# Attention stage: the row-max PSUM ring takes its depth from a list, and is three banks deep where no sampling runs alongside

A Trainium2 kernel in raw Bass, reviewed for correctness before it was run.

## The reference

~~~python
import numpy as np
import jax
import jax.numpy as jnp
def _softmax(x, axis=-1):
    return jax.nn.softmax(x, axis=axis)
def _gelu(x):
    return jax.nn.gelu(x, approximate=True)
def _silu(x):
    return jax.nn.silu(x)
def _sigmoid(x):
    return jax.nn.sigmoid(x)
def _layernorm(x, axis=-1, eps=1e-5):
    m = jnp.mean(x, axis=axis, keepdims=True)
    v = jnp.var(x, axis=axis, keepdims=True)
    return (x - m) / jnp.sqrt(v + eps)
def _scatter_add(tgt, idx, src, axis=0):
    return tgt.at[idx].add(src)
def _segment_sum(src, seg, n):
    return jax.ops.segment_sum(src, seg, n)
kernel_name = 'mk_conv_attn_hybrid_d2_conv_nhwc256_c996b6'
def setup_inputs(seed: int = 0):
    np.random.seed(seed)
    _w = jnp.asarray
    def _rec_inputs():
        import jax
        import jax.numpy as jnp
        _gk = jax.random.key(seed)
        x = -0.0005207 + 1.001 * jax.random.normal(jax.random.fold_in(_gk, 1), (2, 64, 64, 256), jnp.float32)
        return x
    x = _rec_inputs()
    def _L0_conv_setup():
        import jax, jax.numpy as jnp
        import numpy as np
        from jax import lax
        B, H, W, C, G, K = (2, 64, 64, 256, 8, 9)
        CQ = C // 4
        HC = C // G
        PTS = np.array([[-1, -1], [-1, 0], [-1, 1], [0, -1], [0, 0], [0, 1], [1, -1], [1, 0], [1, 1]], np.float32)
        def _dwconv_nhwc(x, w, b):
            ch = x.shape[-1]
            y = lax.conv_general_dilated(x, w, (1, 1), 'SAME', dimension_numbers=('NHWC', 'HWIO', 'NHWC'), feature_group_count=ch)
            return y + b
        def _pconv_nchw(x, w):
            dc = w.shape[0]
            x1 = lax.conv_general_dilated(x[:, :dc], w, (1, 1), 'SAME', dimension_numbers=('NCHW', 'OIHW', 'NCHW'))
            return jnp.concatenate([x1, x[:, dc:]], axis=1)
        def _flow_warp(x, flow):
            N, Cc, Hh, Ww = x.shape
            Kk = flow.shape[1] // 2
            fl = flow.reshape(N, Kk, 2, Hh, Ww).transpose(0, 3, 4, 1, 2)
            gy, gx = jnp.meshgrid(jnp.arange(Hh, dtype=x.dtype), jnp.arange(Ww, dtype=x.dtype), indexing='ij')
            base = jnp.stack([gx, gy], axis=-1)
            coords = base[None, :, :, None, :] + fl
            cx = jnp.clip(coords[..., 0], 0.0, Ww - 1)
            cy = jnp.clip(coords[..., 1], 0.0, Hh - 1)
            x0 = jnp.floor(cx)
            y0 = jnp.floor(cy)
            wx = (cx - x0).reshape(N, 1, -1)
            wy = (cy - y0).reshape(N, 1, -1)
            x0i = x0.astype(jnp.int32)
            y0i = y0.astype(jnp.int32)
            x1i = jnp.minimum(x0i + 1, Ww - 1)
            y1i = jnp.minimum(y0i + 1, Hh - 1)
            xf = x.reshape(N, Cc, Hh * Ww)
            def gather(yi, xi):
                idx = (yi * Ww + xi).reshape(N, -1)
                return jax.vmap(lambda im, ix: im[:, ix])(xf, idx)
            v00 = gather(y0i, x0i)
            v01 = gather(y0i, x1i)
            v10 = gather(y1i, x0i)
            v11 = gather(y1i, x1i)
            out = v00 * (1 - wx) * (1 - wy) + v01 * wx * (1 - wy) + v10 * (1 - wx) * wy + v11 * wx * wy
            return out.reshape(N, Cc, Hh, Ww, Kk).transpose(0, 1, 4, 2, 3)
        key = jax.random.key(seed)
        ks = jax.random.split(key, 13)
        n = lambda i, shp, s: jax.random.normal(ks[i], shp, jnp.float32) * s
        return {'x': jax.random.normal(ks[0], (B, H, W, C), jnp.float32), 'qkv_w': n(1, (C, 3 * C), C ** (-0.5)), 'qkv_b': n(2, (3 * C,), 0.02), 'dw_w': n(3, (3, 3, 1, 3 * C), 1.0 / 3.0), 'dw_b': n(4, (3 * C,), 0.02), 'off_pconv_w': n(5, (G, CQ, CQ, 3, 3), (CQ * 9) ** (-0.5)), 'off_w': n(6, (G, 2 * K, C), 0.1 * C ** (-0.5)), 'off_b': n(7, (G, 2 * K), 0.1), 'mask_pconv_w': n(8, (CQ, CQ, 3, 3), (CQ * 9) ** (-0.5)), 'mask_w': n(9, (K, C), C ** (-0.5)), 'mask_b': n(10, (K,), 0.02), 'proj_w': n(11, (C, C), C ** (-0.5)), 'proj_b': n(12, (C,), 0.02)}
    _L0_conv_all = _L0_conv_setup()
    _L0_conv_in = {k: v for k, v in _L0_conv_all.items() if k in ('qkv_w', 'qkv_b', 'dw_w', 'dw_b', 'off_pconv_w', 'off_w', 'off_b', 'mask_pconv_w', 'mask_w', 'mask_b', 'proj_w', 'proj_b', )}
    del _L0_conv_all
    def _L1_attn_setup():
        import jax, jax.numpy as jnp
        import numpy as np
        from jax import lax
        NUM_HEADS = 8
        HEAD_DIM = 32
        def conv1d_same(x, w, b):
            y = lax.conv_general_dilated(x, w, window_strides=(1,), padding='SAME', dimension_numbers=('NWC', 'WIO', 'NWC'))
            return y + b
        key = jax.random.key(seed)
        ks = jax.random.split(key, 9)
        B, T, C = (8, 2048, 256)
        K = 3
        s = 1.0 / np.sqrt(K * C)
        return {'x': jax.random.normal(ks[0], (B, T, C), dtype=jnp.float32), 'Wq': jax.random.normal(ks[1], (K, C, C), dtype=jnp.float32) * s, 'bq': jnp.zeros((C,), dtype=jnp.float32), 'Wk': jax.random.normal(ks[2], (K, C, C), dtype=jnp.float32) * s, 'bk': jnp.zeros((C,), dtype=jnp.float32), 'Wv': jax.random.normal(ks[3], (K, C, C), dtype=jnp.float32) * s, 'bv': jnp.zeros((C,), dtype=jnp.float32), 'Wo': jax.random.normal(ks[4], (K, C, C), dtype=jnp.float32) * s, 'bo': jnp.zeros((C,), dtype=jnp.float32)}
    _L1_attn_all = _L1_attn_setup()
    _L1_attn_in = {k: v for k, v in _L1_attn_all.items() if k in ('Wq', 'bq', 'Wk', 'bk', 'Wv', 'bv', 'Wo', 'bo', )}
    del _L1_attn_all
    def _L1_ffn_setup():
        import math
        import jax, jax.numpy as jnp
        import numpy as np
        CAPACITY_FACTOR = 1.25
        key = jax.random.key(seed)
        ks = jax.random.split(key, 5)
        B, L, D, F, E = (8, 8192, 256, 1024, 8)
        h = jax.random.normal(ks[0], (B, L, D), dtype=jnp.float32)
        gate_w = jax.random.normal(ks[1], (D, E), dtype=jnp.float32) * 0.02
        gate_b = jnp.zeros((E,), dtype=jnp.float32)
        w1 = jax.random.normal(ks[2], (E, D, F), dtype=jnp.float32) * (1.0 / math.sqrt(D))
        b1 = jnp.zeros((E, F), dtype=jnp.float32)
        w2 = jax.random.normal(ks[3], (E, F, D), dtype=jnp.float32) * (1.0 / math.sqrt(F))
        b2 = jnp.zeros((E, D), dtype=jnp.float32)
        return {'h': h, 'gate_w': gate_w, 'gate_b': gate_b, 'w1': w1, 'b1': b1, 'w2': w2, 'b2': b2}
    _L1_ffn_all = _L1_ffn_setup()
    _L1_ffn_in = {k: v for k, v in _L1_ffn_all.items() if k in ('gate_w', 'gate_b', 'w1', 'b1', 'w2', 'b2', )}
    del _L1_ffn_all
    return {
        "x": x,
        "L0_conv_qkv_w": _L0_conv_in["qkv_w"],
        "L0_conv_qkv_b": _L0_conv_in["qkv_b"],
        "L0_conv_dw_w": _L0_conv_in["dw_w"],
        "L0_conv_dw_b": _L0_conv_in["dw_b"],
        "L0_conv_off_pconv_w": _L0_conv_in["off_pconv_w"],
        "L0_conv_off_w": _L0_conv_in["off_w"],
        "L0_conv_off_b": _L0_conv_in["off_b"],
        "L0_conv_mask_pconv_w": _L0_conv_in["mask_pconv_w"],
        "L0_conv_mask_w": _L0_conv_in["mask_w"],
        "L0_conv_mask_b": _L0_conv_in["mask_b"],
        "L0_conv_proj_w": _L0_conv_in["proj_w"],
        "L0_conv_proj_b": _L0_conv_in["proj_b"],
        "L1_attn_Wq": _L1_attn_in["Wq"],
        "L1_attn_bq": _L1_attn_in["bq"],
        "L1_attn_Wk": _L1_attn_in["Wk"],
        "L1_attn_bk": _L1_attn_in["bk"],
        "L1_attn_Wv": _L1_attn_in["Wv"],
        "L1_attn_bv": _L1_attn_in["bv"],
        "L1_attn_Wo": _L1_attn_in["Wo"],
        "L1_attn_bo": _L1_attn_in["bo"],
        "L1_ffn_gate_w": _L1_ffn_in["gate_w"],
        "L1_ffn_gate_b": _L1_ffn_in["gate_b"],
        "L1_ffn_w1": _L1_ffn_in["w1"],
        "L1_ffn_b1": _L1_ffn_in["b1"],
        "L1_ffn_w2": _L1_ffn_in["w2"],
        "L1_ffn_b2": _L1_ffn_in["b2"],
    }
def reference(x, L0_conv_qkv_w, L0_conv_qkv_b, L0_conv_dw_w, L0_conv_dw_b, L0_conv_off_pconv_w, L0_conv_off_w, L0_conv_off_b, L0_conv_mask_pconv_w, L0_conv_mask_w, L0_conv_mask_b, L0_conv_proj_w, L0_conv_proj_b, L1_attn_Wq, L1_attn_bq, L1_attn_Wk, L1_attn_bk, L1_attn_Wv, L1_attn_bv, L1_attn_Wo, L1_attn_bo, L1_ffn_gate_w, L1_ffn_gate_b, L1_ffn_w1, L1_ffn_b1, L1_ffn_w2, L1_ffn_b2):
    import jax
    import jax.numpy as jnp
    def _L0_conv_ref(x, qkv_w, qkv_b, dw_w, dw_b, off_pconv_w, off_w, off_b, mask_pconv_w, mask_w, mask_b, proj_w, proj_b):
        import jax, jax.numpy as jnp
        import numpy as np
        from jax import lax
        B, H, W, C, G, K = (2, 64, 64, 256, 8, 9)
        CQ = C // 4
        HC = C // G
        PTS = np.array([[-1, -1], [-1, 0], [-1, 1], [0, -1], [0, 0], [0, 1], [1, -1], [1, 0], [1, 1]], np.float32)
        def _dwconv_nhwc(x, w, b):
            ch = x.shape[-1]
            y = lax.conv_general_dilated(x, w, (1, 1), 'SAME', dimension_numbers=('NHWC', 'HWIO', 'NHWC'), feature_group_count=ch)
            return y + b
        def _pconv_nchw(x, w):
            dc = w.shape[0]
            x1 = lax.conv_general_dilated(x[:, :dc], w, (1, 1), 'SAME', dimension_numbers=('NCHW', 'OIHW', 'NCHW'))
            return jnp.concatenate([x1, x[:, dc:]], axis=1)
        def _flow_warp(x, flow):
            N, Cc, Hh, Ww = x.shape
            Kk = flow.shape[1] // 2
            fl = flow.reshape(N, Kk, 2, Hh, Ww).transpose(0, 3, 4, 1, 2)
            gy, gx = jnp.meshgrid(jnp.arange(Hh, dtype=x.dtype), jnp.arange(Ww, dtype=x.dtype), indexing='ij')
            base = jnp.stack([gx, gy], axis=-1)
            coords = base[None, :, :, None, :] + fl
            cx = jnp.clip(coords[..., 0], 0.0, Ww - 1)
            cy = jnp.clip(coords[..., 1], 0.0, Hh - 1)
            x0 = jnp.floor(cx)
            y0 = jnp.floor(cy)
            wx = (cx - x0).reshape(N, 1, -1)
            wy = (cy - y0).reshape(N, 1, -1)
            x0i = x0.astype(jnp.int32)
            y0i = y0.astype(jnp.int32)
            x1i = jnp.minimum(x0i + 1, Ww - 1)
            y1i = jnp.minimum(y0i + 1, Hh - 1)
            xf = x.reshape(N, Cc, Hh * Ww)
            def gather(yi, xi):
                idx = (yi * Ww + xi).reshape(N, -1)
                return jax.vmap(lambda im, ix: im[:, ix])(xf, idx)
            v00 = gather(y0i, x0i)
            v01 = gather(y0i, x1i)
            v10 = gather(y1i, x0i)
            v11 = gather(y1i, x1i)
            out = v00 * (1 - wx) * (1 - wy) + v01 * wx * (1 - wy) + v10 * (1 - wx) * wy + v11 * wx * wy
            return out.reshape(N, Cc, Hh, Ww, Kk).transpose(0, 1, 4, 2, 3)
        Bb, Hh, Ww, Cc = x.shape
        P = Hh * Ww
        scale = HC ** (-0.5)
        qkv = x @ qkv_w + qkv_b
        qkv = _dwconv_nhwc(qkv, dw_w, dw_b)
        q = qkv[..., :Cc]
        k_map = jnp.transpose(qkv[..., Cc:2 * Cc], (0, 3, 1, 2))
        v_map = jnp.transpose(qkv[..., 2 * Cc:], (0, 3, 1, 2))
        q_nchw = jnp.transpose(q, (0, 3, 1, 2))
        xm = _pconv_nchw(q_nchw, mask_pconv_w)
        mask = jnp.einsum('bchw,oc->bohw', xm, mask_w) + mask_b[None, :, None, None]
        base = jnp.asarray(np.stack([(PTS * (2 * g + 1)).reshape(-1) for g in range(G)], axis=0))
        k_list, v_list = ([], [])
        for g in range(G):
            xo = _pconv_nchw(q_nchw, off_pconv_w[g])
            off = jnp.einsum('bchw,oc->bohw', xo, off_w[g]) + off_b[g][None, :, None, None] + base[g][None, :, None, None]
            sl = slice(g * HC, (g + 1) * HC)
            k_list.append(_flow_warp(k_map[:, sl], off) * mask[:, None])
            v_list.append(_flow_warp(v_map[:, sl], off) * mask[:, None])
        def arrange(lst):
            t = jnp.stack(lst, axis=0).transpose(1, 0, 4, 5, 3, 2)
            return t.reshape(Bb, G, P, K, HC)
        k = arrange(k_list)
        v = arrange(v_list)
        qh = q.reshape(Bb, Hh, Ww, G, HC).transpose(0, 3, 1, 2, 4).reshape(Bb, G, P, HC) * scale
        attn = jnp.einsum('bgpc,bgpkc->bgpk', qh, k)
        attn = jax.nn.softmax(attn, axis=-1)
        out = jnp.einsum('bgpk,bgpkc->bgpc', attn, v)
        out = out.transpose(0, 2, 1, 3).reshape(Bb, Hh, Ww, Cc)
        return out @ proj_w + proj_b
    def _L1_attn_ref(x, Wq, bq, Wk, bk, Wv, bv, Wo, bo):
        import jax, jax.numpy as jnp
        import numpy as np
        from jax import lax
        NUM_HEADS = 8
        HEAD_DIM = 32
        def conv1d_same(x, w, b):
            y = lax.conv_general_dilated(x, w, window_strides=(1,), padding='SAME', dimension_numbers=('NWC', 'WIO', 'NWC'))
            return y + b
        B, T, C = x.shape
        q = conv1d_same(x, Wq, bq)
        k = conv1d_same(x, Wk, bk)
        v = conv1d_same(x, Wv, bv)
        def split(t):
            return t.reshape(B, T, NUM_HEADS, HEAD_DIM).transpose(0, 2, 1, 3)
        q, k, v = (split(q), split(k), split(v))
        scale = 1.0 / jnp.sqrt(jnp.float32(HEAD_DIM))
        logits = jnp.einsum('bhqd,bhkd->bhqk', q, k) * scale
        attn = jax.nn.softmax(logits, axis=-1)
        ctx = jnp.einsum('bhqk,bhkd->bhqd', attn, v)
        ctx = ctx.transpose(0, 2, 1, 3).reshape(B, T, C)
        out = x + conv1d_same(ctx, Wo, bo)
        return out
    def _L1_ffn_ref(h, gate_w, gate_b, w1, b1, w2, b2):
        import math
        import jax, jax.numpy as jnp
        import numpy as np
        CAPACITY_FACTOR = 1.25
        B, L, D = h.shape
        E = gate_w.shape[1]
        T = B * L
        C = max(1, math.ceil(CAPACITY_FACTOR * T / E))
        x = h.reshape(T, D)
        logits = x @ gate_w + gate_b
        probs = jax.nn.softmax(logits, axis=-1)
        idx = jnp.argmax(probs, axis=-1)
        prb = jnp.take_along_axis(probs, idx[:, None], axis=1)[:, 0]
        one_hot = jax.nn.one_hot(idx, E, dtype=jnp.float32)
        pos = (jnp.cumsum(one_hot, axis=0) * one_hot).sum(-1).astype(jnp.int32) - 1
        kept = pos < C
        pos_safe = jnp.where(kept, pos, C)
        buf = jnp.zeros((E, C, D), dtype=h.dtype).at[idx, pos_safe].set(x, mode='drop')
        hmid = jax.nn.relu(jnp.einsum('ecd,edf->ecf', buf, w1) + b1[:, None, :])
        ybuf = jnp.einsum('ecf,efd->ecd', hmid, w2) + b2[:, None, :]
        pos_g = jnp.minimum(pos, C - 1)
        y_tok = ybuf[idx, pos_g] * (prb * kept)[:, None]
        y = y_tok.reshape(B, L, D)
        y = jnp.nan_to_num(y, nan=0.0, posinf=10000.0, neginf=-10000.0)
        return y
    def _gn(v, G=32, eps=1e-5):
        B_, H_, W_, C_ = v.shape
        g = v.reshape(B_, H_, W_, G, C_ // G)
        m = jnp.mean(g, axis=(1, 2, 4), keepdims=True)
        s = jnp.var(g, axis=(1, 2, 4), keepdims=True)
        return ((g - m) / jnp.sqrt(s + eps)).reshape(v.shape)
    def _ln_c(v, eps=1e-6):
        m = jnp.mean(v, axis=-1, keepdims=True)
        s = jnp.var(v, axis=-1, keepdims=True)
        return (v - m) / jnp.sqrt(s + eps)
    def _ln_t(v, eps=1e-5):
        m = jnp.mean(v, axis=-1, keepdims=True)
        s = jnp.var(v, axis=-1, keepdims=True)
        return (v - m) / jnp.sqrt(s + eps)
    def _to_tokens(v):
        B_, H_, W_, C_ = v.shape
        return v.reshape(B_, H_ * W_, C_)
    def _from_tokens(t, like):
        return t.reshape(like.shape)
    x = x + _L0_conv_ref(_gn(x), L0_conv_qkv_w, L0_conv_qkv_b, L0_conv_dw_w, L0_conv_dw_b, L0_conv_off_pconv_w, L0_conv_off_w, L0_conv_off_b, L0_conv_mask_pconv_w, L0_conv_mask_w, L0_conv_mask_b, L0_conv_proj_w, L0_conv_proj_b)
    t = _to_tokens(x)
    t = t + _L1_attn_ref(_ln_t(t), L1_attn_Wq, L1_attn_bq, L1_attn_Wk, L1_attn_bk, L1_attn_Wv, L1_attn_bv, L1_attn_Wo, L1_attn_bo)
    t = t + _L1_ffn_ref(_ln_t(t), L1_ffn_gate_w, L1_ffn_gate_b, L1_ffn_w1, L1_ffn_b1, L1_ffn_w2, L1_ffn_b2)
    x = _from_tokens(t, x)
    return x
_drawn_inputs = setup_inputs
def setup_inputs(seed=0):
    import zlib
    import numpy as np
    out = dict(_drawn_inputs(seed))
    spreads = {'L1_attn_bq': (0.0, 2.0),
     'L1_attn_bk': (0.0, 2.0),
     'L1_attn_bv': (0.0, 0.1),
     'L1_attn_bo': (0.0, 0.1),
     'L1_ffn_gate_b': (0.0, 0.1),
     'L1_ffn_b1': (0.0, 0.8),
     'L1_ffn_b2': (0.0, 0.8)}
    factors = {'L0_conv_proj_b': 2.818}
    for name, (base, spread) in spreads.items():
        noise = np.random.default_rng([zlib.crc32(name.encode()), seed]).standard_normal(out[name].shape)
        drawn = base * np.exp(spread * noise) if base else spread * noise
        out[name] = jnp.asarray(drawn.astype(out[name].dtype))
    for name, factor in factors.items():
        out[name] = (out[name] * factor).astype(out[name].dtype)
    return out
~~~

## The kernel before

This version passed the check below.

Parts that the change does not touch are left out, as marked.

~~~python
from contextlib import ExitStack
import concourse.bass as bass
from concourse import mybir
F32 = mybir.dt.float32
F32R = mybir.dt.float32r
U32 = mybir.dt.uint32
ALU = mybir.AluOpType
ACT = mybir.ActivationFunctionType
AX_X = mybir.AxisListType.X
P = 128
B, H, W, C = 2, 64, 64, 256
N = H * W
CH = C // P
TILES = N // P
G, K, HC = 8, 9, C // 8
CQ = C // 4
TAPS = 9
SAMPLES = G * K
OFFS = 2 * SAMPLES + K
PW = W + 2
PADDED = (H + 2) * PW
KVPAD = N + P
KVWIN = P + W + 1
MT = 3 * C // P
CHUNK = 512
CHUNKS = N // CHUNK
HEADS, HD = 8, 32
QB = 1024
QBS = N // QB
BLOCKS = N // P
ROWS = 3 * HD + 2
STEPS_A = HEADS * QBS
NORM = 5
P_SLOTS, LAG = 3, 2
E, F, CAP = 8, 4 * C, 5 * B * N // (4 * 8)
ROUND = float(2 ** 23)
HALF = 15
REC = 5 * SAMPLES
# ... lines 39 to 56 left out
class Room:
    def __init__(self, nc, stack, stage):
        self.nc, self.stack, self.stage = nc, stack, stage
    def sb(self, name, shape, dt=F32):
        return self.stack.enter_context(self.nc.sbuf_tensor(f"{self.stage}_{name}", shape, dt))
    def ps(self, name, shape, dt=F32):
        return self.stack.enter_context(self.nc.psum_tensor(f"{self.stage}_{name}", shape, dt))
    def sem(self, name):
        sem = self.nc.alloc_semaphore(name=f"{self.stage}_{name}")
        self.stack.sems.append(sem)
        return sem
def prepare_weights(nc, stack, block, d, s, keep, offset_w):
# ... lines 69 to 71 left out
    FILLS = 16
# ... lines 73 to 109 left out
def stage_maps(nc, d, s, keep, offset_w):
    with Stage(nc) as stack:
# ... lines 112 to 143 left out
        Q_COPIES = (3, 1)
        LEFT = 2
        ROWS_V = H - LEFT * CHUNK // W
        PER = MT * CHUNKS
        DVE_STEPS = CH * CHUNKS + 7 + MT * (TAPS - 1)
# ... lines 149 to 188 left out
        def _(pe):
            pe.wait_ge(wts, 80)
            pe.wait_ge(diag_made, MT * TAPS)
            with pe.Fori(0, B) as b:
# ... lines 193 to 207 left out
                for i in range(PER):
                    m, c = divmod(i, CHUNKS)
                    if c == 0 and m >= 2:
                        depthwise(m - 2)
                    pe.wait_ge(pad_full, PER * b + max(i - 3, 0))
                    for h in range(CH):
                        mm = pe.matmul(ps[i % 4][:, :], w[:, h, m * P:(m + 1) * P],
# ... lines 215 to 255 left out
        def _(dve):
            dve.wait_ge(wts, 80)
            dve.wait_ge(edges, 4)
            with dve.Fori(0, B) as b:
# ... lines 260 to 273 left out
                dve.wait_ge(grp_var, b + 1)
                dve.tensor_scalar(veps[:, :], ps_g[:, CH:2 * CH], 1e-5, None, ALU.add).then_inc(var_ready, 1)
                dve.wait_ge(std_ready, b + 1)
                t.link(dve.reciprocal(rstd[:, :], std[:, :]))
# ... lines 278 to 304 left out
class Tables:
# ... lines 306 to 348 left out
    def multiply(self, pe, i, u):
# ... lines 350 to 362 left out
        for c in range(4):
            pe.wait_ge(self.kv_act if c < 2 else self.kv_dve, 4 * i + (2 * u if u else 0))
            at = (c // 2) * W + c % 2
            for m in range(2 * CH):
                mm = pe.transpose(self.ps_kv[c][:, m * P:(m + 1) * P], self.kvwin[u][:, m, at:at + P], self.keep.ident[:, :])
            mm.then_inc(self.kv_mm, 1)
    def corner(self, u, c):
        return (self.rows[u][:, :, c, :, :].rearrange("p g a c -> p a g c"),
                self.ps_kv[c][:, :].rearrange("p (a g c) -> p a g c", a=2, g=G))
    def copy_out(self, act, i, u):
# ... lines 373 to 402 left out
    def records(self, dve, i):
        CALC = 9
# ... lines 405 to 407 left out
        t.link(dve.tensor_tensor(self.pos[:, :, :], self.off[:, :, 0:2 * SAMPLES], self.grid[:, bass.ds(2 * i, 2), :], ALU.add))
        t.link(dve.tensor_scalar(self.pos[:, :, :], self.pos[:, :, :], 0.0, float(W - 1), ALU.max, ALU.min))
        t.link(dve.tensor_scalar(self.low[:, :, :], self.pos[:, :, :], ROUND, -ROUND, ALU.add, ALU.add))
        t.link(dve.tensor_tensor(self.tmp[:, :, :], self.low[:, :, :], self.pos[:, :, :], ALU.is_gt))
# ... lines 412 to 431 left out
def stage_tables(nc, d, s, keep, offset_w, b):
    with Stage(nc) as stack:
        ta = Tables(nc, stack, d, s, keep, offset_w, b)
        block = stack.enter_context(nc.Block())
        TURNS = TILES // 2
# ... lines 437 to 465 left out
class Sampling:
# ... lines 467 to 503 left out
    def ps_in_one_bank(self, r):
        ps = r.ps("sums", [P, 512])
        self.ps_sum = [ps[:, i * P:(i + 1) * P] for i in range(2)]
        self.ps_proj = ps[:, C:2 * C]
    def load_constants(self, sp):
        sp.dma_start(self.proj_w[:, :, :], self.d["proj_w"].rearrange("(h p) n -> p h n", p=P)).then_inc(self.const_in, 16)
# ... lines 510 to 529 left out
    def gather(self, pool, n, turn, u, g):
        if g == 0:
            pool.wait_ge(self.tile_in[u], 32 * turn + 32)
        pool.wait_ge(self.values_made, G * n + g + 1)
        pool.sem_inc(self.slots_free, 1)
        for k in range(K):
            pool.indirect_dma_start(
                out=self.slot[g][:, k, :, :, :].rearrange("p c a n -> p (c a n)"), out_offset=None,
                in_=self.s["table"][self.b].rearrange("t p (g n) -> (t p g) n", g=G),
                in_offset=bass.IndirectOffsetOnAxis(ap=self.rec[u][:, g * K + k:g * K + k + 1].bitcast(U32), axis=0),
            ).then_inc(self.gathered[g], 16)
    def begin(self, dve):
        dve.wait_ge(self.const_in, 32)
        dve.sem_inc(self.values_made, G)
    def tally(self, dve, n):
        return Tally(dve, self.chain, self.STEPS * n)
    def tile_start(self, dve, t, n, turn, u):
        dve.wait_ge(self.tile_in[u], 32 * turn + 32)
# ... lines 548 to 557 left out
    def scores(self, dve, t, n, g):
        k = self.slot[g][:, :, :, 0, :].rearrange("p k c n -> p (k c) n")
        dve.wait_ge(self.chain, t.base + t.n)
        t.inc(dve.tensor_reduce(self.dots[g // 4][:, g % 4, :, :].rearrange("p k c -> p (k c)"), k, AX_X, ALU.add))
    def logits(self, dve, t, n, i):
        dots = self.dots[i][:, :, :, :].rearrange("p g k c -> p (g k) c")
        dve.wait_ge(self.chain, t.base + t.n)
        t.link(dve.tensor_tensor(dots, dots, self.corner[i][:, :, :, :].rearrange("p k y x -> p k (y x)"), ALU.mult))
        t.link(dve.tensor_reduce(self.logit[i][:, :, :].rearrange("p g k -> p (g k)"), dots, AX_X, ALU.add))
        t.link(dve.tensor_reduce(self.top[i][:, :], self.logit[i][:, :, :], AX_X, ALU.max))
        dve.tensor_tensor(self.logit[i][:, :, :], self.logit[i][:, :, :],
                          self.top[i][:, :].unsqueeze(2).to_broadcast([P, 4, K]), ALU.subtract).then_inc(self.logits_made, 1)
    def weights(self, dve, t, n, i):
        dve.wait_ge(self.probs_made, 2 * n + i + 1)
        t.link(dve.tensor_reduce(self.total[i][:, :], self.prob[i][:, :, :], AX_X, ALU.add))
        t.link(dve.reciprocal(self.share[i][:, :], self.total[i][:, :]))
        t.link(dve.tensor_tensor(self.prob[i][:, :, :], self.prob[i][:, :, :],
# ... lines 575 to 578 left out
    def piece(self, dve, t, n, turn, u, slot):
        i, m = divmod(slot, HALF)
        if i > 1:
            return
        if slot == 0:
            self.tile_start(dve, t, n, turn, u)
# ... lines 585 to 618 left out
    def pe_begin(self, pe):
        pe.wait_ge(self.const_in, 32)
        pe.sem_inc(self.values_summed, 1)
    def sum_values(self, pe, n, i, part, parts):
        if part == 0:
            pe.wait_ge(self.values_made, G * n + 4 * i + 4 + G)
            if i == 0:
                pe.wait_ge(self.x1_made, n)
            else:
                pe.wait_ge(self.outT_made, 2 * n + 1)
        step = 4 * K // parts
# ... lines 630 to 639 left out
def stage_sample(nc, d, s, keep, offset_w, b, tables):
    with Stage(nc) as stack:
# ... lines 642 to 645 left out
        PAIRS = TILES // 2
# ... lines 647 to 709 left out
def stage_project(nc, d, s, keep, b):
    with Stage(nc) as stack:
# ... lines 712 to 720 left out
        vT = [r.sb(f"vT{i}", [P, QB]) for i in range(2)]
        va = [r.sb(f"va{i}", [P, 4, QB // P, 2 * HD]) for i in range(2)]
        norm = Norm(r, TILES)
        ps_c = [r.ps(f"c{i}", [P, QB]) for i in range(2)]
        ps_h = [r.ps(f"ps_h{i}", [P, 512]) for i in range(2)]
        ps_v = [r.ps(f"ps_v{i}", [P, 512]) for i in range(2)]
        consts, x_in, edges = r.sem("consts"), r.sem("x_in"), r.sem("edges")
        h_made, hT_mm, hT_made, base_made, base_out = (r.sem(n) for n in ("hm", "hTmm", "hTm", "bm", "bo"))
# ... lines 729 to 733 left out
        STEPS = 6
        @block.sync
        def _(sp):
# ... lines 737 to 744 left out
            with sp.Fori(0, QBS) as c:
                for k in range(4):
                    sp.wait_ge(lo_made, 4 * c + k + 1)
                    u, m = k % 2, k % 2
                    if k < 2:
                        dst = s["q"][b].rearrange("(h q) r n -> h q r n", q=QBS)[4 * m:4 * m + 4, bass.ds(c, 1)]\
                            .rearrange("h q r n -> (h q) r n")
                        order = (hi, hi, lo)
                    else:
                        dst = s["k"][b, 4 * m:4 * m + 4, :, bass.ds(c * QB, QB)]
                        order = (hi, lo, hi)
                    for j, part in enumerate(order):
                        sp.dma_start(dst[:, j * HD:(j + 1) * HD, :], part[u][:, :].bitcast(F32)).then_inc(parts_out[u], 16)
                for m in range(CH):
                    sp.wait_ge(va_made, 4 * c + 2 * m + 2)
                    sp.dma_start(s["v"][b, 4 * m:4 * m + 4, :, bass.ds(c * QB // P * 2 * HD, QB // P * 2 * HD)]
                                 .rearrange("h p n -> p h n"), va[m][:, :, :, :].rearrange("p h k n -> p h (k n)"))\
                        .then_inc(va_out[m], 16)
# ... lines 763 to 773 left out
        def _(pe):
# ... lines 775 to 784 left out
            def turn_v(c, m):
                pe.wait_ge(act_got, STEPS * c + 4 + m + 1)
                for j in range(2):
                    pe.wait_ge(va_made, 4 * c + max(2 * m + j - 1, 0))
                    for i in range(4):
                        mm = pe.transpose(ps_v[j][:, i * P:(i + 1) * P], vT[m][:, (4 * j + i) * P:(4 * j + i + 1) * P],
                                          keep.ident[:, :])
                    mm.then_inc(vT_mm, 1)
            with pe.Fori(0, QBS) as c:
                for k in range(STEPS):
                    kind, m = divmod(k, 2)
                    pe.wait_ge(act_got, STEPS * c + max(k - 1, 0))
                    if k >= 2:
                        pe.wait_ge(lo_made, 4 * c + k - 1)
                    for half in range(QB // CHUNK):
                        for j in range(3 * CH):
                            tap, ch = divmod(j, CH)
                            mm = pe.matmul(ps_c[k % 2][:, half * CHUNK:(half + 1) * CHUNK], w[:, kind, tap, ch, m * P:(m + 1) * P],
                                           hT[:, ch, bass.ds(c * QB + half * CHUNK + tap, CHUNK)],
                                           start=(j == 0), stop=(j == 3 * CH - 1))
                    mm.then_inc(conv_mm, 1)
# ... lines 806 to 808 left out
        def _(act):
# ... lines 810 to 816 left out
            with act.Fori(0, QBS) as c:
                for k in range(STEPS):
                    kind, m = divmod(k, 2)
                    act.wait_ge(conv_mm, STEPS * c + k + 1)
                    if kind < 2:
                        act.wait_ge(parts_out[k % 2], 96 * c + 48 * kind)
                        out = hi[k % 2][:, :]
                    else:
                        act.wait_ge(vT_mm, 4 * c)
                        out = vT[m][:, :]
                    act.activation(out, ps_c[k % 2][:, :], ACT.Identity, bias=wb[:, kind, m:m + 1]).then_inc(act_got, 1)
        @block.vector
        def _(dve):
# ... lines 830 to 843 left out
            with dve.Fori(0, QBS) as c:
# ... lines 845 to 851 left out
                for m in range(CH):
                    dve.wait_ge(va_out[m], 16 * c)
                    for j in range(2):
                        dve.wait_ge(vT_mm, 4 * c + 2 * m + j + 1)
                        dve.tensor_copy(va[m][:, :, 4 * j:4 * j + 4, 0:HD].rearrange("p h k n -> p k h n"),
                                        ps_v[j][:, :].rearrange("p (k h n) -> p k h n", k=4, h=4)).then_inc(va_made, 1)
class Norm:
    def __init__(self, r, tiles):
        self.tiles = tiles
        self.stats = r.sb("stats", [P, tiles, 6])
        self.mean, self.diff, self.var, self.std, self.rstd = (r.sb(n, [P, tiles]) for n in ("mean", "diff", "var", "std", "rstd"))
        self.chain, self.var_made, self.std_made = r.sem("chain"), r.sem("var_made"), r.sem("std_made")
        self.steps = tiles + 6
    def dve(self, dve, x, eps):
        t = Tally(dve, self.chain)
        for i in range(self.tiles):
            t.inc(dve.bn_stats(self.stats[:, i, :], x[:, i, :]))
        dve.wait_ge(self.chain, self.tiles)
        even, odd = self.stats[:, :, 0:3], self.stats[:, :, 3:6]
        t.link(dve.tensor_tensor(self.diff[:, :], even[:, :, 1], odd[:, :, 1], ALU.subtract))
        t.link(dve.scalar_tensor_tensor(out=self.mean[:, :], in0=self.diff[:, :], scalar=0.5, in1=odd[:, :, 1],
                                        op0=ALU.mult, op1=ALU.add))
        t.link(dve.tensor_tensor(self.var[:, :], even[:, :, 2], odd[:, :, 2], ALU.add))
        t.link(dve.scalar_tensor_tensor(out=self.diff[:, :], in0=self.diff[:, :], scalar=float(C) / 4, in1=self.diff[:, :],
                                        op0=ALU.mult, op1=ALU.mult))
        t.link(dve.tensor_tensor(self.var[:, :], self.var[:, :], self.diff[:, :], ALU.add))
        dve.tensor_scalar(self.var[:, :], self.var[:, :], 1.0 / C, eps, ALU.mult, ALU.add).then_inc(self.var_made, 1)
        dve.wait_ge(self.std_made, 1)
        t.link(dve.reciprocal(self.rstd[:, :], self.std[:, :]))
        assert t.n == self.steps
    def act(self, act):
        act.wait_ge(self.var_made, 1)
        act.activation(self.std[:, :], self.var[:, :], ACT.Sqrt).then_inc(self.std_made, 1)
class Attention:
    def __init__(self, nc, stack, s, keep, b):
        r = Room(nc, stack, f"a{b}")
        self.s, self.keep, self.b = s, keep, b
        self.k = [r.sb(f"k{i}", [ROWS, N], F32R) for i in range(2)]
        self.q = [r.sb(f"q{i}", [ROWS, QB], F32R) for i in range(2)]
        self.v = [r.sb(f"v{i}", [P, N // P, 2 * HD]) for i in range(2)]
        self.p = [r.sb(f"p{i}", [P, QB]) for i in range(P_SLOTS)]
        self.chunk_max = r.sb("chunk_max", [P, QB // P, CHUNKS])
        self.row_max = r.sb("row_max", [P, QB // P])
        self.shift = r.sb("shift", [P, QB // P, 2], F32R)
        self.sums = r.sb("sums", [P, CHUNK])
        self.inv = r.sb("inv", [P, CHUNK])
        self.ctx = [r.sb(f"ctx{i}", [HD, QB]) for i in range(2)]
        self.k_in = [r.sem(f"k_in{i}") for i in range(2)]
        self.q_in = [r.sem(f"q_in{i}") for i in range(2)]
        self.ones, self.s_mm, self.exped, self.p_used = r.sem("ones"), r.sem("s_mm"), r.sem("exped"), r.sem("p_used")
        self.max_mm, self.max_got, self.shift_made, self.shift_in = (r.sem(n) for n in ("mmm", "mg", "sm", "si"))
        self.ctx_got, self.ctx_made = r.sem("cg"), r.sem("cm")
        self.ctx_out = [r.sem(f"ctx_out{i}") for i in range(2)]
        self.chain = r.sem("chain")
    def load_q(self, sp, n, u):
        sp.dma_start(self.q[u][0:3 * HD, :].bitcast(F32), self.s["q"][self.b, bass.ds(n, 1)].rearrange("a r n -> (a r) n"))\
            .then_inc(self.q_in[u], 16)
    def load_kv(self, sp, h, par):
        sp.dma_start(self.k[par][0:3 * HD, :].bitcast(F32), self.s["k"][self.b, bass.ds(h, 1)].rearrange("a r n -> (a r) n"))\
            .then_inc(self.k_in[par], 16)
        sp.dma_start(self.v[par][:, :, :].rearrange("p k n -> p (k n)"), self.s["v"][self.b, bass.ds(h, 1)]
                     .rearrange("a p n -> (a p) n")).then_inc(self.k_in[par], 16)
    def first_loads(self, sp):
        self.load_kv(sp, 0, 0)
        self.load_q(sp, 0, 0)
        self.load_q(sp, 1, 1)
    def kv_step(self, sp, h, n, par, last):
        sp.wait_ge(self.p_used, BLOCKS * n + P_SLOTS)
        self.load_kv(sp, h if last else h + 1, 1 - par)
    def sync_step(self, sp, h, n, j, last):
        u = j % 2
        sp.wait_ge(self.s_mm, BLOCKS * n + BLOCKS)
        self.load_q(sp, n if last and j >= 2 else n + 2, u)
        sp.wait_ge(self.ctx_made, n + 1)
        sp.dma_start(self.s["ctx"][self.b, bass.ds(h, 1), :, j * QB:(j + 1) * QB].rearrange("a r n -> (a r) n"),
                     self.ctx[u][:, :]).then_inc(self.ctx_out[u], 16)
    def end_sync(self, sp):
        for u in range(2):
            sp.wait_ge(self.ctx_out[u], 16 * STEPS_A // 2)
            sp.wait_ge(self.q_in[u], 16 * (STEPS_A // 2 + 1))
        sp.wait_ge(self.k_in[0], 32 * 5)
        sp.wait_ge(self.k_in[1], 32 * 4)
    def set_ones(self, pool):
        for k in self.k:
            pool.memset(k[3 * HD:ROWS, :].bitcast(F32), 1.0).then_inc(self.ones, 1)
    def pe_begin(self, pe):
        pe.wait_ge(self.ones, 2)
        pe.wait_ge(self.q_in[0], 16)
        pe.wait_ge(self.k_in[0], 32)
        pe.sem_inc(self.p_used, P_SLOTS)
    def max_chunks(self, pe, base, q, k, a, b):
        for c in range(a, b):
            t, j = divmod(c, CHUNKS)
            pe.wait_ge(self.max_got, base + c + 1)
            pe.matmul(self.ps_max[c % 2], q[0:3 * HD, t * P:(t + 1) * P], k[0:3 * HD, j * CHUNK:(j + 1) * CHUNK],
                      start=True, stop=True).then_inc(self.max_mm, 1)
    def turn_shift(self, pe, base, n):
        pe.wait_ge(self.shift_made, n + 1)
        for j in range(2):
            c = 64 + j
            pe.wait_ge(self.max_got, base + c + 1)
            for i in range(4):
                mm = pe.transpose(self.ps_max[j][0:2, i * P:(i + 1) * P], self.shift[:, 4 * j + i, :].bitcast(F32),
                                  self.keep.ident[:, :])
            mm.then_inc(self.max_mm, 1)
    def weigh(self, pe, n, k, q, kb):
        if kb == 0:
            pe.wait_ge(self.shift_in, n + 1)
        pe.wait_ge(self.exped, BLOCKS * n + kb + 1)
        for i in range(2):
            mm = pe.matmul(self.ps_s[kb % 2][:, i * CHUNK:(i + 1) * CHUNK], k[:, kb * P:(kb + 1) * P],
                           q[:, i * CHUNK:(i + 1) * CHUNK], start=True, stop=True)
        mm.then_inc(self.s_mm, 1)
    def sum_block(self, pe, n, v, kb):
        if kb == 0:
            pe.wait_ge(self.ctx_got, n)
        pe.wait_ge(self.exped, BLOCKS * n + kb + 3)
        for i in range(2):
            mm = pe.matmul(self.ps_ctx[i * 2 * HD:(i + 1) * 2 * HD, :], v[:, kb, :], self.p[kb % P_SLOTS][:, i * CHUNK:(i + 1) * CHUNK],
                           start=(kb == 0), stop=(kb == BLOCKS - 1))
        mm.then_inc(self.p_used, 1)
    def next_waits(self, pe, hp, par, j):
        pe.wait_ge(self.q_in[1 - j % 2], self.q_count(hp, par, j))
        if j == 3:
            pe.wait_ge(self.k_in[1 - par], 32 * hp + 32 * (1 + par))
    def q_count(self, hp, par, j):
        return 16 * (4 * hp + 2 * par + (j + 1) // 2 + 1)
    def act_begin(self, act):
        act.sem_inc(self.exped, 2)
    def exp_block(self, act, n, kb):
        act.wait_ge(self.s_mm, BLOCKS * n + kb + 1)
        act.wait_ge(self.p_used, BLOCKS * n + kb + 1)
        act.activation(self.p[kb % P_SLOTS][:, :], self.ps_s[kb % 2], ACT.Exp, scale=float(HD) ** -0.5).then_inc(self.exped, 1)
    def copy_sums(self, act, n):
        act.wait_ge(self.p_used, BLOCKS * n + BLOCKS + P_SLOTS)
        act.wait_ge(self.ctx_made, n)
        act.activation(self.sums[:, :], self.ps_ctx, ACT.Copy).then_inc(self.ctx_got, 1)
    def dve_begin(self, dve):
        dve.sem_inc(self.max_got, 2)
    def max_got_chunks(self, dve, base, a, b):
        for c in range(a, b):
            t, j = divmod(c, CHUNKS)
            dve.wait_ge(self.max_mm, base + c + 1)
            dve.tensor_reduce(self.chunk_max[:, t, j:j + 1], self.ps_max[c % 2], AX_X, ALU.max).then_inc(self.max_got, 1)
    def make_shift(self, dve, base, t):
        dve.wait_ge(self.max_got, base + 66)
        t.link(dve.tensor_reduce(self.row_max[:, :], self.chunk_max[:, :, :], AX_X, ALU.max))
        t.link(dve.tensor_scalar(self.shift[:, :, 0], self.row_max[:, :], -1.0, None, ALU.mult))
        dve.scalar_tensor_tensor(out=self.shift[:, :, 1], in0=self.row_max[:, :], scalar=-1.0,
                                 in1=self.shift[:, :, 0].bitcast(F32), op0=ALU.mult, op1=ALU.subtract).then_inc(self.shift_made, 1)
    def place_shift(self, dve, base, q):
        for j in range(2):
            dve.wait_ge(self.max_mm, base + 65 + j)
            dve.tensor_copy(q[3 * HD:ROWS, j * CHUNK:(j + 1) * CHUNK], self.ps_max[j][0:2, :]).then_inc(self.max_got, 1)
        dve.wait_ge(self.max_got, base + 68)
        dve.sem_inc(self.shift_in, 1)
    def normalize_piece(self, dve, n, u, turns, piece, t):
        step = CHUNK // (NORM - 1)
        if piece == 0:
            dve.wait_ge(self.ctx_got, n + 1)
        if piece < NORM - 1:
            at = slice(piece * step, (piece + 1) * step)
            t.inc(dve.reciprocal(self.inv[:, at], self.sums[:, at]))
            return
        dve.wait_ge(self.chain, t.base + t.n)
        dve.wait_ge(self.ctx_out[u], turns)
        for i in range(2):
            lo = 2 * HD * i
            t.link(dve.tensor_tensor(self.ctx[u][:, i * CHUNK:(i + 1) * CHUNK], self.sums[lo:lo + HD, :],
                                    self.inv[lo + HD:lo + 2 * HD, :], ALU.mult))
        dve.sem_inc(self.ctx_made, 1)
def chunks_by(kb, sampling):
    if not sampling:
        return 2 * kb if kb <= NORM else min(64, 2 * NORM + (64 - 2 * NORM) * (kb - NORM) // (28 - NORM))
    return min(64, 2 * (kb + sum(kb > slot for slot in (9, HALF + 9))))
def stage_attention(nc, d, s, keep, b, sample=None):
    with Stage(nc) as stack:
        at = Attention(nc, stack, s, keep, b)
        r = Room(nc, stack, f"at{b}")
        at.ps_s = [r.ps(f"s{i}", [P, QB])[:, :] for i in range(2)]
        at.ps_max = [r.ps(f"max{i}", [P, CHUNK])[:, :] for i in range(2)]
        at.ps_ctx = r.ps("ctx", [P, CHUNK])[:, :]
        sa = None
        if sample is not None:
            sa = Sampling(nc, stack, d, s, keep, sample)
            sa.ps_in_one_bank(r)
        block = stack.enter_context(nc.Block())
        PARTS = 12
        FIRST = HALF + 1
        LAST = TILES - 1
        TURN = BLOCKS if sa else 29
        LINKS = NORM + 3
        def chunks(kb):
            return (chunks_by(kb - 1, sa is not None), chunks_by(kb, sa is not None)) if kb else (0, 0)
        @block.sync
        def _(sp):
            at.first_loads(sp)
            if sa:
                sa.load_constants(sp)
                for u in range(2):
                    sa.load_tile(sp, u, u)
                    sa.load_x(sp, u, u)
            def pair(hp, first, last):
                for par in range(2):
                    for j in range(4):
                        n, u = 8 * hp + 4 * par + j, j % 2
                        ends = last and par == 1
                        if j == 0:
                            at.kv_step(sp, 2 * hp + par, n, par, ends)
                        if sa and not (first and par == 0 and j == 0):
                            sa.store_tile(sp, n - 1, 1 - u)
                            if not (ends and j == 3):
                                sa.load_x(sp, n + 1, 1 - u)
                        if sa and not (ends and j >= 2):
                            sa.reload(sp, n, u)
                        at.sync_step(sp, 2 * hp + par, n, j, ends)
            pair(0, True, False)
            with sp.Fori(1, HEADS // 2 - 1) as hp:
                pair(hp, False, False)
            pair(HEADS // 2 - 1, False, True)
            at.end_sync(sp)
            if sa:
                sa.store_tile(sp, LAST, LAST % 2)
                sa.wait_stores(sp)
        @block.gpsimd
        def _(pool):
# ... lines 1078 to 1084 left out
        def _(pe):
# ... lines 1086 to 1097 left out
            def pair(hp, first):
                for par in range(2):
                    for j in range(4):
                        u, n = j % 2, 8 * hp + 4 * par + j
                        base = 66 * (n + 1)
                        nq, nk = at.q[1 - u], at.k[par if j < 3 else 1 - par]
                        for kb in range(BLOCKS):
                            done, upto = chunks(kb)
# ... lines 1106 to 1151 left out
        def _(dve):
# ... lines 1153 to 1159 left out
            def step(i, u, n, first):
# ... lines 1161 to 1174 left out
                if first:
                    for _ in range(LINKS - 2):
                        dve.sem_inc(at.chain, 1)
                        t.n += 1
                assert t.n == LINKS and (not sa or ts.n == sa.STEPS), (t.n, ts.n)
# ... lines 1180 to 1189 left out
def stage_mix(nc, d, s, keep, b):
    with Stage(nc) as stack:
        r = Room(nc, stack, f"x{b}")
        SLOTS = 4
        ctx = r.sb("ctx", [P, CH, N + 2])
        w = r.sb("w", [P, 3, CH, C])
        x = r.sb("x", [P, TILES, C])
        oT = [r.sb(f"oT{i}", [P, CH, CHUNK]) for i in range(2)]
        h = [r.sb(f"h{i}", [P, C]) for i in range(SLOTS)]
        hT = [r.sb(f"hT{i}", [P, CH, P]) for i in range(2)]
        gw = r.sb("gw", [P, CH, E])
        gb = r.sb("gb", [P, E])
        norm = Norm(r, TILES)
        ps_o = [r.ps(f"ps_o{i}", [P, 512]) for i in range(2)]
        ps_t = [r.ps(f"ps_t{i}", [P, 512]) for i in range(2)]
        ps_h = [r.ps(f"ps_h{i}", [P, 512]) for i in range(2)]
        ps_g = r.ps("ps_g", [P, TILES * E])
        ctx_in, consts, x_in, edges = r.sem("ctx_in"), r.sem("consts"), r.sem("x_in"), r.sem("edges")
        o_mm, oT_made, t_mm, t_made, t_out = (r.sem(n) for n in ("o_mm", "oT_made", "t_mm", "t_made", "t_out"))
# ... lines 1209 to 1211 left out
        TURNS = TILES // SLOTS
# ... lines 1213 to 1235 left out
        def _(pe):
# ... lines 1237 to 1239 left out
            with pe.Fori(0, CHUNKS // 2) as i:
                for u in range(2):
                    c = 2 * i + u
                    pe.wait_ge(oT_made, 2 * c)
                    for m in range(CH):
                        for j in range(3 * CH):
                            tap, ch = divmod(j, CH)
                            mm = pe.matmul(ps_o[m][:, :], w[:, tap, ch, m * P:(m + 1) * P],
                                           ctx[:, ch, bass.ds(2 * i * CHUNK + u * CHUNK + tap, CHUNK)],
                                           start=(j == 0), stop=(j == 3 * CH - 1))
                        mm.then_inc(o_mm, 1)
# ... lines 1251 to 1313 left out
def stage_route(nc, d, s, keep):
    with Stage(nc) as stack:
        r = Room(nc, stack, "r")
        ALL = B * TILES
# ... lines 1318 to 1323 left out
        to_row = r.sb("to_row", [P, ALL], U32)
        ps_rank, ps_each = r.ps("ps_rank", [P, 512]), r.ps("ps_each", [P, 512])
        consts, h_in, chain = r.sem("consts"), r.sem("h_in"), r.sem("chain")
        less, exped, hot_made, counted, rows_made, sent = (r.sem(n) for n in ("less", "exped", "hot", "counted", "rows", "sent"))
# ... lines 1328 to 1346 left out
        def _(dve):
            t = Tally(dve, chain)
            def tokens(v):
                return v[:, :].unsqueeze(2).to_broadcast([P, ALL, E])
            def experts(v):
                return v[:, :].unsqueeze(1).to_broadcast([P, ALL, E])
            def tt(out, a, b, op):
                t.link(dve.tensor_tensor(out, a, b, op))
            gate = keep.gate[:, :, :]
            dve.wait_ge(consts, 64)
            t.link(dve.tensor_reduce(top[:, :], gate, AX_X, ALU.max))
            tt(hot[:, :, :], gate, tokens(top), ALU.is_equal)
            tt(hot[:, :, :], hot[:, :, :], experts(prio), ALU.mult)
            t.link(dve.tensor_reduce(best[:, :], hot[:, :, :], AX_X, ALU.max))
            tt(rank[:, :, :], hot[:, :, :], tokens(best), ALU.is_equal)
            dve.tensor_copy(hot[:, :, :], rank[:, :, :]).then_inc(hot_made, 1)
            dve.tensor_tensor(exps[:, :, :], gate, tokens(top), ALU.subtract).then_inc(less, 1)
            dve.wait_ge(exped, 1)
            t.link(dve.tensor_reduce(total[:, :], exps[:, :, :], AX_X, ALU.add))
            t.link(dve.reciprocal(prob[:, :], total[:, :]))
            dve.wait_ge(counted, 1)
# ... lines 1368 to 1378 left out
            tt(src[:, :, :], src[:, :, :], hot[:, :, :], ALU.mult)
            t.link(dve.tensor_reduce(place[:, :], src[:, :, :], AX_X, ALU.add))
            tt(hot[:, :, :], hot[:, :, :], experts(first), ALU.mult)
            t.link(dve.tensor_reduce(expert[:, :], hot[:, :, :], AX_X, ALU.add))
            t.link(dve.tensor_scalar(kept[:, :], place[:, :], float(CAP), None, ALU.is_lt))
            tt(keep.answer_w[:, :], prob[:, :], kept[:, :], ALU.mult)
            t.link(dve.tensor_scalar(work[:, :, 0], kept[:, :], -float(2 * E * CAP), float(2 * E * CAP), ALU.mult, ALU.add))
            t.link(dve.tensor_scalar(place[:, :], place[:, :], float(CAP - 1), None, ALU.min))
            tt(row[:, :], expert[:, :], place[:, :], ALU.add)
            t.link(dve.tensor_copy(keep.answer_row[:, :], row[:, :]))
            dve.tensor_tensor(to_row[:, :], row[:, :], work[:, :, 0], ALU.add).then_inc(rows_made, 1)
        @block.gpsimd
        def _(pool):
            pool.wait_ge(rows_made, 1)
            pool.wait_ge(h_in, 16)
            for t in range(ALL):
                pool.indirect_dma_start(
                    out=s["buf"], out_offset=bass.IndirectOffsetOnAxis(ap=to_row[:, t:t + 1], axis=0),
                    in_=h[:, t, :], in_offset=None, bounds_check=E * CAP - 1, oob_is_err=False).then_inc(sent, 16)
            pool.wait_ge(sent, 16 * ALL)
def stage_experts(nc, d, s, keep):
    with Stage(nc) as stack:
        r = Room(nc, stack, "e")
        RT = CAP // P
        FT = F // P
        PIECES = [(a, min(a + CHUNK, CAP)) for a in range(0, CAP, CHUNK)]
# ... lines 1405 to 1411 left out
        y = [r.sb(f"y{i}", [P, RT, C]) for i in range(2)]
        ps_x = [r.ps(f"ps_x{i}", [P, 512]) for i in range(2)]
        ps_m = [r.ps(f"ps_m{i}", [P, 512]) for i in range(4)]
        ps_y = [r.ps(f"ps_y{i}", [P, 512]) for i in range(2)]
        in_sem = [r.sem(f"in{i}") for i in range(2)]
        xT_mm, xT_made, m_mm, m_made, y_mm, y_made = (r.sem(n) for n in ("xT_mm", "xT_made", "m_mm", "m_made", "y_mm", "y_made"))
        y_out = [r.sem(f"y_out{i}") for i in range(2)]
        block = stack.enter_context(nc.Block())
        LOADS = 5 * 16
        XS, MS = RT, FT * len(PIECES)
        TWO = E // 2
# ... lines 1423 to 1447 left out
        def _(pe):
            with pe.Fori(0, TWO) as i:
                for u in range(2):
                    e = 2 * i + u
                    pe.wait_ge(in_sem[u], LOADS * (i + 1))
                    for k in range(XS):
                        pe.wait_ge(xT_made, XS * e + max(k - 1, 0))
                        for h in range(CH):
                            mm = pe.transpose(ps_x[k % 2][:, h * P:(h + 1) * P], x[u][:, k, h * P:(h + 1) * P], keep.ident[:, :])
                        mm.then_inc(xT_mm, 1)
                    pe.wait_ge(xT_made, XS * e + XS)
                    for k in range(MS):
                        m, (a, z) = k // len(PIECES), PIECES[k % len(PIECES)]
                        pe.wait_ge(m_made, MS * e + max(k - 3, 0))
                        for h in range(CH):
                            mm = pe.matmul(ps_m[k % 4][:, 0:z - a], w1[u][:, h, m * P:(m + 1) * P], xT[:, h, a:z],
# ... lines 1464 to 1466 left out
                    for k in range(RT):
                        pe.wait_ge(y_made, RT * e + max(k - 1, 0))
                        for m in range(FT):
                            mm = pe.matmul(ps_y[k % 2][:, 0:C], mid[:, m, k * P:(k + 1) * P], w2[u][:, m, :],
# ... lines 1471 to 1473 left out
        def _(act):
            with act.Fori(0, TWO) as i:
                for u in range(2):
# ... lines 1477 to 1484 left out
                    for k in range(MS):
                        m, (a, z) = k // len(PIECES), PIECES[k % len(PIECES)]
                        act.wait_ge(m_mm, MS * e + k + 1)
                        act.activation(mid[:, m, a:z], ps_m[k % 4][:, 0:z - a], ACT.Relu, bias=b1[u][:, m:m + 1]).then_inc(m_made, 1)
# ... lines 1489 to 1498 left out
def stage_combine(nc, d, s, keep, out):
    with Stage(nc) as stack:
        r = Room(nc, stack, "c")
        GT = 8
        GROUPS = B * TILES // GT
# ... lines 1504 to 1520 left out
        def _(pool):
            for t in range(B * TILES):
                pool.indirect_dma_start(out=y[:, t, :], out_offset=None, in_=s["y"],
                                        in_offset=bass.IndirectOffsetOnAxis(ap=keep.answer_row[:, t:t + 1], axis=0))\
                    .then_inc(got[t // GT], 16)
# ... lines 1526 to 1558 left out
def scratch(nc):
    def dram(name, shape, dt=F32):
        return nc.dram_tensor(f"s_{name}", shape, dt).ap()
    return {
        "dwq": dram("dwq", [B, 4, P, (H + 2) * W]),
        "dwkv": dram("dwkv", [B, 2 * CH, P, KVPAD]),
        "rec": dram("rec", [B, TILES, P, REC]),
        "qpix": dram("qpix", [B, TILES, P, C]),
        "base": dram("base", [B, TILES, P, C]),
        "q": dram("q", [B, STEPS_A, 3 * HD, QB]),
        "k": dram("k", [B, HEADS, 3 * HD, N]),
        "v": dram("v", [B, HEADS, P, N // P * 2 * HD]),
        "ctx": dram("ctx", [B, HEADS, HD, N]),
        "t2": dram("t2", [B, TILES, P, C]),
        "h2": dram("h2", [B, TILES, P, C]),
# ... lines 1574 to 1577 left out
    }
def build(nc, d, out, upto=None, s=None):
    s = s or scratch(nc)
    with ExitStack() as stack:
# ... lines 1582 to 1607 left out
def lay_out(inputs):
# ... lines 1609 to 1615 left out
    io = {
# ... lines 1617 to 1627 left out
        "gcol": np.tile(np.repeat(np.arange(G), K), (P, 1)).astype(f),
# ... lines 1629 to 1644 left out
        "prio": np.tile(E - np.arange(E), (P, 1)).astype(f),
        "first": np.tile(CAP * np.arange(E), (P, 1)).astype(f),
# ... lines 1647 to 1650 left out
def kernel(**inputs):
# ... lines 1652 to 1657 left out
    for name, a in lay_out(inputs).items():
        arrays[f"in_{name}"] = a
        d[name] = nc.dram_tensor(f"in_{name}", a.shape, mb.dt.from_np(a.dtype), kind="ExternalInput").ap()
    out = nc.dram_tensor("out", [B, N, C], F32, kind="ExternalOutput").ap()
# ... lines 1662 to 1665 left out
~~~

## The change

The row-max pass of the attention stage alternates TensorE score chunks and VectorE max reductions over two PSUM banks. In the attention stage that does not carry the sampling work, one PSUM bank is idle, so the ring becomes three deep there and TensorE may run one chunk further ahead of VectorE. A helper, `max_bank`, picks the bank from the chunk index. The starting credit and the two VectorE waits on `max_got` are written in terms of the ring's length, so the same code serves both depths.

~~~diff
--- before.py
+++ after.py
@@ -902,8 +902,10 @@
         self.max_mm, self.max_got, self.shift_made, self.shift_in = (r.sem(n) for n in ("mmm", "mg", "sm", "si"))
         self.ctx_got, self.ctx_made = r.sem("cg"), r.sem("cm")
         self.ctx_out = [r.sem(f"ctx_out{i}") for i in range(2)]
         self.chain = r.sem("chain")
+    def max_bank(self, c):
+        return self.ps_max[c % len(self.ps_max)]
     def load_q(self, sp, n, u):
         sp.dma_start(self.q[u][0:3 * HD, :].bitcast(F32), self.s["q"][self.b, bass.ds(n, 1)].rearrange("a r n -> (a r) n"))\
             .then_inc(self.q_in[u], 16)
     def load_kv(self, sp, h, par):
@@ -942,17 +944,17 @@
     def max_chunks(self, pe, base, q, k, a, b):
         for c in range(a, b):
             t, j = divmod(c, CHUNKS)
             pe.wait_ge(self.max_got, base + c + 1)
-            pe.matmul(self.ps_max[c % 2], q[0:3 * HD, t * P:(t + 1) * P], k[0:3 * HD, j * CHUNK:(j + 1) * CHUNK],
+            pe.matmul(self.max_bank(c), q[0:3 * HD, t * P:(t + 1) * P], k[0:3 * HD, j * CHUNK:(j + 1) * CHUNK],
                       start=True, stop=True).then_inc(self.max_mm, 1)
     def turn_shift(self, pe, base, n):
         pe.wait_ge(self.shift_made, n + 1)
         for j in range(2):
             c = 64 + j
             pe.wait_ge(self.max_got, base + c + 1)
             for i in range(4):
-                mm = pe.transpose(self.ps_max[j][0:2, i * P:(i + 1) * P], self.shift[:, 4 * j + i, :].bitcast(F32),
+                mm = pe.transpose(self.max_bank(c)[0:2, i * P:(i + 1) * P], self.shift[:, 4 * j + i, :].bitcast(F32),
                                   self.keep.ident[:, :])
             mm.then_inc(self.max_mm, 1)
     def weigh(self, pe, n, k, q, kb):
         if kb == 0:
@@ -986,25 +988,25 @@
         act.wait_ge(self.p_used, BLOCKS * n + BLOCKS + P_SLOTS)
         act.wait_ge(self.ctx_made, n)
         act.activation(self.sums[:, :], self.ps_ctx, ACT.Copy).then_inc(self.ctx_got, 1)
     def dve_begin(self, dve):
-        dve.sem_inc(self.max_got, 2)
+        dve.sem_inc(self.max_got, len(self.ps_max))
     def max_got_chunks(self, dve, base, a, b):
         for c in range(a, b):
             t, j = divmod(c, CHUNKS)
             dve.wait_ge(self.max_mm, base + c + 1)
-            dve.tensor_reduce(self.chunk_max[:, t, j:j + 1], self.ps_max[c % 2], AX_X, ALU.max).then_inc(self.max_got, 1)
+            dve.tensor_reduce(self.chunk_max[:, t, j:j + 1], self.max_bank(c), AX_X, ALU.max).then_inc(self.max_got, 1)
     def make_shift(self, dve, base, t):
-        dve.wait_ge(self.max_got, base + 66)
+        dve.wait_ge(self.max_got, base + 64 + len(self.ps_max))
         t.link(dve.tensor_reduce(self.row_max[:, :], self.chunk_max[:, :, :], AX_X, ALU.max))
         t.link(dve.tensor_scalar(self.shift[:, :, 0], self.row_max[:, :], -1.0, None, ALU.mult))
         dve.scalar_tensor_tensor(out=self.shift[:, :, 1], in0=self.row_max[:, :], scalar=-1.0,
                                  in1=self.shift[:, :, 0].bitcast(F32), op0=ALU.mult, op1=ALU.subtract).then_inc(self.shift_made, 1)
     def place_shift(self, dve, base, q):
         for j in range(2):
             dve.wait_ge(self.max_mm, base + 65 + j)
-            dve.tensor_copy(q[3 * HD:ROWS, j * CHUNK:(j + 1) * CHUNK], self.ps_max[j][0:2, :]).then_inc(self.max_got, 1)
-        dve.wait_ge(self.max_got, base + 68)
+            dve.tensor_copy(q[3 * HD:ROWS, j * CHUNK:(j + 1) * CHUNK], self.max_bank(64 + j)[0:2, :]).then_inc(self.max_got, 1)
+        dve.wait_ge(self.max_got, base + 66 + len(self.ps_max))
         dve.sem_inc(self.shift_in, 1)
     def normalize_piece(self, dve, n, u, turns, piece, t):
         step = CHUNK // (NORM - 1)
         if piece == 0:
@@ -1028,9 +1030,9 @@
     with Stage(nc) as stack:
         at = Attention(nc, stack, s, keep, b)
         r = Room(nc, stack, f"at{b}")
         at.ps_s = [r.ps(f"s{i}", [P, QB])[:, :] for i in range(2)]
-        at.ps_max = [r.ps(f"max{i}", [P, CHUNK])[:, :] for i in range(2)]
+        at.ps_max = [r.ps(f"max{i}", [P, CHUNK])[:, :] for i in range(3 if sample is None else 2)]
         at.ps_ctx = r.ps("ctx", [P, CHUNK])[:, :]
         sa = None
         if sample is not None:
             sa = Sampling(nc, stack, d, s, keep, sample)
~~~

## The check

The check is the build for the chip, then a run in the instruction-level simulator with its race detector on. The run must end, and the outputs must be finite and agree with the reference within bounds. The ways it can end:

A. it passes
B. a data race: two accesses to the same memory (SBUF, PSUM or DRAM) that nothing orders, a PSUM bank conflict among them
C. a semaphore race: a wait that different increments can meet, or an increment or clear that is not ordered with a wait and can change what the wait sees
D. deadlock or hang: instructions wait on each other for ever, whether the build finds the cycle, the simulator stops, or the run times out
E. NaN or inf turns up in an output or on the way
F. wrong values: finite, but they differ from the reference by more than the check allows
G. a read of memory that was never written or still holds another tile's data, or an access out of bounds
H. the build refuses the kernel: no space, an operand or instruction that the hardware rules do not allow, or a check of the builder such as low-precision accumulation
I. the chip stops the program with an error

## The review, before the run

**PSUM space.** `ps_s` is two tensors of [128, 1024] fp32, two banks each, so four banks. `ps_ctx` takes one. Without sampling the ring takes three, for a total of 8. With sampling it stays at two and `sa.ps_in_one_bank(r)` takes one, again 8. The sampling form already passed with all eight in use, so `keep` holds no PSUM.

**Ring phase across steps.** `max_bank` uses the local index `c`, while the semaphores count `base + c` with `base = 66 * (n + 1)`. This is safe only if 66 is a multiple of the depth. 66 = 3·22 = 2·33, so both depths keep phase across steps and `Fori` trips. This place deserves the least trust, and it holds.

**PE write after DVE read.** `max_got` equals 3 + finished reads. `pe.wait_ge(self.max_got, base + c + 1)` therefore means at least `base + c - 2` reads, that is, reads through index `base + c - 3`. That index is the previous user of the same bank. With two banks the same line gives `base + c - 2`. The first three waits (1, 2, 3) are met by `dve.sem_inc(self.max_got, len(self.ps_max))`. The fourth needs the first reduction.

**DVE read after PE write.** `dve.wait_ge(self.max_mm, base + c + 1)` is unchanged, and both sides index with `max_bank(c)`.

**Shift transposes.** Indices 64 and 65 now land in banks 1 and 2; at depth two they stay in 0 and 1. The PE side uses `max_bank(c)` with `c = 64 + j`, and `place_shift` reads `max_bank(64 + j)`, so they agree. `turn_shift` also waits on `shift_made`, which follows all 64 reductions, so banks 1 and 2 (last used by chunks 61 and 62) are free.

**Step boundary.** The next step's chunk 0 goes to bank 0, last used by chunk 63. Chunk 1 goes to bank 1 and needs reads ≥ next base − 1, so the first shift copy is done. Chunk 2 goes to bank 2 and needs both copies. Chunk 0's own wait no longer implies the first shift copy. That loses nothing: it reads only `q[0:3 * HD]` and `k[0:3 * HD]`, while the copy writes rows 96–97. `weigh` at `kb == 0` still waits for `shift_in`, and `chunks(0)` is (0, 0).

**Full-count waits.** `make_shift` waits for `base + 64 + 3`, exactly 64 reads of this step. `place_shift` waits for `base + 66 + 3`, exactly both copies. A constant left at 66 or 68 would have admitted a stale last maximum; both were converted. All increments of `max_got` shown come from DVE in order, so no wait has a second way to be met.

**Reuse of other buffers.** `chunk_max` is overwritten only after the linked `row_max` reduction. `shift` is rewritten only after `place_shift` has seen `max_mm` reach `base + 66`, when the transposes are finished. The reloads of `q` and `k` hang on `s_mm` and `p_used`, which are untouched.

**Deadlock.** The PE and DVE program orders are unchanged. An extra credit only relaxes PE, and the larger DVE thresholds are matched by the larger starting credit.

**Uninitialised reads and numerics.** Each chunk matmul has `start=True` and fills the bank before the reduction reads it. The copies read only the two rows that the transposes wrote. The arithmetic is identical. `ps_max` is assigned before `dve_begin` takes its length.

**Residual doubt.** Some omitted line of the stage could hold a fixed `max_got` count. The shown methods appear to own that protocol, and a stale count could at worst be one too lax.

Chances: A 92%, B 3%, C 1%, D 1%, E 0.5%, F 1%, G 0.5%, H 1%, I 0%.

Forecast: A

## The result

The version passed the check.

## Which parts matter

Each of these was run through the same check:

- the change without its part at lines 990 to 990 (from `dve.sem_inc(self.max_got, 2)`) of the kernel before: deadlocked ("DeadlockException: Deadlock detected! / simulate(): machine quiescent with 10 timeline(s) still parked — deadlock: /   core 0 I-15957: parked on SemWait { wait: SyncWait { sync_type: semaphore, id: 105, ant_name: Some("a1_s_mm"), wait_mode: sem_ge_imm, wait_value: Some(32), wait_reg: None }, receive_overhead_ns: 0 }")
- the change without its part at lines 995 to 997 (from `dve.tensor_reduce(self.chunk_max[:, t, j:j + 1], self.ps_max[c % 2], A`) of the kernel before: failed with a data race ("PsumBankConflict: PSUM bank conflict (core 0): DVE READ(at1_max0) and the earlier PE WRITE(at1_max0) both use PSUM bank 4, partitions 0-31, and nothing orders them: the earlier instruction is PE instruction #14329 and engine DVE is only synchronized with PE instructions through #14328. Two engines may not access one 2048-byte PSUM bank within the same 32-partition quadrant at the same time, reads included and whether or not their bytes overlap (here partitions 0-127 on PE and 0-127 on DVE): the bank is one single-ported RAM per partition and the hardware")
- the change without its part at lines 1005 to 1032 (from `dve.tensor_copy(q[3 * HD:ROWS, j * CHUNK:(j + 1) * CHUNK], self.ps_max`) of the kernel before: passed the check

## Why

**Phase of the ring.** `return self.ps_max[c % len(self.ps_max)]` uses the chunk index inside a step, while the semaphores count on from `base = 66 * (n + 1)`. The two agree from step to step because 66 is a multiple of both 2 and 3. The last indices of a step, 63, 64 and 65, lie in banks 0, 1 and 2, and the next step begins again at bank 0. A depth of four would break this, since 66 leaves 2 over. The next chunk 0 would go to bank 0 while its wait covered reads only through local index 62, and index 64 had used bank 0 since. The order would then rest on the wait for `shift_in` in `weigh`, if the TensorE lines left out place it before that chunk (not run; a depth of four would also need a ninth bank).

**TensorE write after VectorE read.** `max_got` is the starting credit plus the finished reads. With credit 3, `pe.wait_ge(self.max_got, base + c + 1)` means reads through index `base + c - 3`, the previous user of the same bank.

**VectorE read after TensorE write.** `dve.wait_ge(self.max_mm, base + c + 1)` orders the read only if both sides choose the same bank. In the run that left out lines 995 to 997, the reduction read `self.ps_max[c % 2]` while the matmul wrote `max_bank(c)`. At c = 2 the reduction would read `max0` and wait for chunk 2, while chunk 3 may be writing `max0`. The tool reports this kind of conflict: a DVE read and a PE write of `at1_max0`, with the write one PE instruction past what DVE was synchronised with. DVE is reported on partitions 0-127, so the reader is the reduction and not the two-row copy.

**Credit against thresholds.** In code order on VectorE, the credit comes in `dve_begin`, then the step's reductions, then `make_shift`, then the copies of `place_shift`. The copies need the shift transposes, and those wait for `shift_made`, which `make_shift` raises. With the credit left at 2, `max_got` reaches at most `base + 66` before `make_shift`, which waits for `base + 64 + 3 = base + 67`. VectorE therefore waits for an increment that only its own later copies could give. TensorE stops at `shift_made`, so `shift_in` never comes and no score block is made. The run without line 990 deadlocked, and one parked wait was for `a1_s_mm` at 32, which score blocks feed.

**Full-count waits.** `base + 64 + len(self.ps_max)` demands all 64 reductions, and `base + 66 + len(self.ps_max)` demands both copies. With three banks, a 66 left in `make_shift` would let the last reduction be unfinished. A 68 left in `place_shift` would raise `shift_in` before the second copy into `q` was known to be done. Neither was run alone: the second run put back the 66 together with the bank index, and the bank conflict came first.

**Space.** `ps_s` takes four banks, the ring three and `ps_ctx` one, which makes eight. The tool places `at1_max0` in bank 4, as this count expects, and the full version built.

**What the runs do not settle.** The run without lines 1005 to 1032 passed, but that part also holds the allocation of the third bank. Without it the depth is two, `max_bank(64 + j)` is bank `j` and the waits are the old 66 and 68. That run shows that the other rewritten formulas pass the check at depth two. It says nothing of `place_shift` at depth three, which rests on the count above and on the pass of the whole change.

## On a chip

Nothing shown says whether the third bank makes the stage faster on a chip, because no timing is printed. The Trainium skill's page "PSUM — Partial Sum Buffer" says the hardware does not arbitrate a collision but raises an error and may return wrong data, so on a chip it is the choice of banks and the semaphore order checked here that must keep the two engines apart.

## The review in hindsight

The forecast was right. The deciding step was the phase check, "66 = 3·22 = 2·33", together with reading each wait as credit plus finished reads. The run without line 990 confirms the stated pairing of "the larger DVE thresholds" with "the larger starting credit", and the run without lines 995 to 997 confirms the need for both engines to index with `max_bank(c)`.

"This is safe only if 66 is a multiple of the depth" is stronger than the printed code shows, because the wait for `shift_in` in `weigh` may also stand before the next step's chunk 0. Another sentence is imprecise: "A constant left at 66 or 68 would have admitted a stale last maximum". That fits the 66 in `make_shift`, which guards the read of `chunk_max`. The 68 in `place_shift` guards the second copy into rows 96 and 97 of `q`; left as it was, it would have released `shift_in` too early. The line `dve.sem_inc(self.shift_in, 1)` directly after that wait shows it. The forecast did not depend on either.

## What to carry to other kernels

When a ring's depth becomes a parameter, find every number that held the old depth: the bank index on both engines, the starting credit, and each wait that means "all reads done". Here a stale credit against new thresholds deadlocked, and a stale index on one engine gave a PSUM bank conflict. If the index restarts in each step while the semaphore counts on, check that the step's length is a multiple of the depth, or that another wait orders the reuse of the banks or slots from one step to the next. When a run with a part left out passes, see whether that part also holds the allocation; if it does, the run tested only the old depth.
